# Per-token couplings of the first two FFN cycles taken from the feature-major coupling buffer by DMA instead of by extra TensorE outputs

A Trainium2 kernel in raw Bass, reviewed for correctness before it was run.

## The reference

~~~python
import numpy as np
import jax
import jax.numpy as jnp
def _softmax(x, axis=-1):
    return jax.nn.softmax(x, axis=axis)
def _gelu(x):
    return jax.nn.gelu(x, approximate=True)
def _silu(x):
    return jax.nn.silu(x)
def _sigmoid(x):
    return jax.nn.sigmoid(x)
def _layernorm(x, axis=-1, eps=1e-05):
    m = jnp.mean(x, axis=axis, keepdims=True)
    v = jnp.var(x, axis=axis, keepdims=True)
    return (x - m) / jnp.sqrt(v + eps)
def _scatter_add(tgt, idx, src, axis=0):
    return tgt.at[idx].add(src)
def _segment_sum(src, seg, n):
    return jax.ops.segment_sum(src, seg, n)
kernel_name = 'mk_xattn_ffn_d1_seqx_r4_727180'
def setup_inputs(seed: int=0):
    np.random.seed(seed)
    _w = jnp.asarray
    def _rec_inputs():
        import jax
        import jax.numpy as jnp
        _rk = jax.random.key(seed)
        x = 7.22e-05 + 1 * jax.random.normal(jax.random.fold_in(_rk, 1), (64, 256, 256), jnp.float32)
        _lenS = 256 - jax.random.randint(jax.random.fold_in(_rk, 7), (64,), 0, max(1, 256 // 4) + 1, jnp.int32)
        _lenS2 = 120 - jax.random.randint(jax.random.fold_in(_rk, 8), (64,), 0, max(1, 120 // 4) + 1, jnp.int32)
        _ctx_1024P = jax.random.normal(jax.random.fold_in(_rk, 11), (64, 16, 256), jnp.float32)
        _ctx_1024c = jax.random.dirichlet(jax.random.fold_in(_rk, 511), 0.3 * jnp.ones((16,), jnp.float32), (64, 120))
        _ctx_1024t = jnp.einsum('bsk,bkd->bsd', _ctx_1024c, _ctx_1024P)
        _ctx_1024t = _ctx_1024t * jax.lax.rsqrt(jnp.mean(jnp.square(_ctx_1024t)) + 1e-12) * 0.953939
        ctx_1024 = 4.13588e-05 + 0.999923 * (_ctx_1024t + 0.3 * jax.random.normal(jax.random.fold_in(_rk, 611), (64, 120, 256), jnp.float32))
        _validS = jnp.arange(256)[None, :] < _lenS[:, None]
        _validS2 = jnp.arange(120)[None, :] < _lenS2[:, None]
        _causal = jnp.tril(jnp.ones((256, 256), dtype=bool))
        mask_Bx1xS2_bk0 = jnp.logical_not(jnp.broadcast_to(_validS2[:, None, :], (64, 1, 120)))
        return (x, ctx_1024, mask_Bx1xS2_bk0)
    x, ctx_1024, mask_Bx1xS2_bk0 = _rec_inputs()
    def _L0_xattn_setup():
        import jax, jax.numpy as jnp
        import numpy as np
        B, S, E, H = (4, 512, 256, 16)
        DH = E // H
        def _make_heads(v, n_heads):
            b, n, e = v.shape
            return jnp.moveaxis(v.reshape(b, n, n_heads, e // n_heads), -2, 0)
        key = jax.random.key(seed)
        k1, k2, k3, k4, k5 = jax.random.split(key, 5)
        return {'query': jax.random.normal(k1, (B, S, E), dtype=jnp.float32), 'key': jax.random.normal(k2, (B, S, E), dtype=jnp.float32), 'value': jax.random.normal(k3, (B, S, E), dtype=jnp.float32), 'mask': jax.random.randint(k4, (B, 1, S), 0, 2).astype(bool), 'W_out': jax.random.normal(k5, (E, E), dtype=jnp.float32) / np.sqrt(E), 'scale': jnp.asarray(1.0, dtype=jnp.float32), 'log_C': jnp.asarray(np.log(10.0), dtype=jnp.float32)}
    _L0_xattn_all = _L0_xattn_setup()
    _L0_xattn_in = {k: v for k, v in _L0_xattn_all.items() if k in ('W_out', 'scale', 'log_C')}
    del _L0_xattn_all
    def _L0_ffn_setup():
        import jax, jax.numpy as jnp
        import numpy as np
        B, S, DIM = (4, 1024, 256)
        BASE_COUPLING = 0.1
        NUM_CYCLES = 3
        def _gelu(x):
            return jax.nn.gelu(x, approximate=False)
        def _coupling_net(h, w1, b1, w2, b2, w3, b3, w4, b4):
            h = _gelu(h @ w1 + b1)
            h = _gelu(h @ w2 + b2)
            h = _gelu(h @ w3 + b3)
            return jax.nn.sigmoid(h @ w4 + b4)
        def _global_net(h, w1, b1, w2, b2, w3, b3):
            h = _gelu(h @ w1 + b1)
            h = _gelu(h @ w2 + b2)
            return jax.nn.sigmoid(h @ w3 + b3)
        def _twist(x):
            o_r, o_i, p_r, p_i = jnp.split(x, 4, axis=-1)
            return jnp.concatenate([p_r, -p_i, -o_r, o_i], axis=-1)
        key = jax.random.key(seed)
        ks = jax.random.split(key, 9)
        d = DIM
        def w(k, fan_in, fan_out):
            return jax.random.normal(k, (fan_in, fan_out), dtype=jnp.float32) / np.sqrt(fan_in).astype(np.float32)
        inp = {'x': jax.random.normal(ks[0], (B, S, d), dtype=jnp.float32)}
        cn_dims = [(d, d), (d, d // 2), (d // 2, d // 4), (d // 4, 1)]
        for i, (a, b) in enumerate(cn_dims):
            inp[f'cn_w{i + 1}'] = w(ks[1 + i], a, b)
            inp[f'cn_b{i + 1}'] = jnp.zeros((b,), dtype=jnp.float32)
        gc_dims = [(d, d // 2), (d // 2, d // 4), (d // 4, 1)]
        for i, (a, b) in enumerate(gc_dims):
            inp[f'gc_w{i + 1}'] = w(ks[5 + i], a, b)
            inp[f'gc_b{i + 1}'] = jnp.zeros((b,), dtype=jnp.float32)
        inp['adaptive_range'] = jnp.full((1,), 0.2, dtype=jnp.float32)
        return inp
    _L0_ffn_all = _L0_ffn_setup()
    _L0_ffn_in = {k: v for k, v in _L0_ffn_all.items() if k in ('cn_w1', 'cn_b1', 'cn_w2', 'cn_b2', 'cn_w3', 'cn_b3', 'cn_w4', 'cn_b4', 'gc_w1', 'gc_b1', 'gc_w2', 'gc_b2', 'gc_w3', 'gc_b3', 'adaptive_range')}
    del _L0_ffn_all
    return {'x': x, 'ctx_1024': ctx_1024, 'mask_Bx1xS2_bk0': mask_Bx1xS2_bk0, 'L0_xattn_W_out': _L0_xattn_in['W_out'], 'L0_xattn_scale': _L0_xattn_in['scale'], 'L0_xattn_log_C': _L0_xattn_in['log_C'], 'L0_ffn_cn_w1': _L0_ffn_in['cn_w1'], 'L0_ffn_cn_b1': _L0_ffn_in['cn_b1'], 'L0_ffn_cn_w2': _L0_ffn_in['cn_w2'], 'L0_ffn_cn_b2': _L0_ffn_in['cn_b2'], 'L0_ffn_cn_w3': _L0_ffn_in['cn_w3'], 'L0_ffn_cn_b3': _L0_ffn_in['cn_b3'], 'L0_ffn_cn_w4': _L0_ffn_in['cn_w4'], 'L0_ffn_cn_b4': _L0_ffn_in['cn_b4'], 'L0_ffn_gc_w1': _L0_ffn_in['gc_w1'], 'L0_ffn_gc_b1': _L0_ffn_in['gc_b1'], 'L0_ffn_gc_w2': _L0_ffn_in['gc_w2'], 'L0_ffn_gc_b2': _L0_ffn_in['gc_b2'], 'L0_ffn_gc_w3': _L0_ffn_in['gc_w3'], 'L0_ffn_gc_b3': _L0_ffn_in['gc_b3'], 'L0_ffn_adaptive_range': _L0_ffn_in['adaptive_range']}
def reference(x, ctx_1024, mask_Bx1xS2_bk0, L0_xattn_W_out, L0_xattn_scale, L0_xattn_log_C, L0_ffn_cn_w1, L0_ffn_cn_b1, L0_ffn_cn_w2, L0_ffn_cn_b2, L0_ffn_cn_w3, L0_ffn_cn_b3, L0_ffn_cn_w4, L0_ffn_cn_b4, L0_ffn_gc_w1, L0_ffn_gc_b1, L0_ffn_gc_w2, L0_ffn_gc_b2, L0_ffn_gc_w3, L0_ffn_gc_b3, L0_ffn_adaptive_range):
    import jax
    import jax.numpy as jnp
    def _L0_xattn_ref(query, key, value, mask, W_out, scale, log_C):
        import jax, jax.numpy as jnp
        import numpy as np
        B, S, E, H = (4, 512, 256, 16)
        DH = E // H
        def _make_heads(v, n_heads):
            b, n, e = v.shape
            return jnp.moveaxis(v.reshape(b, n, n_heads, e // n_heads), -2, 0)
        q = _make_heads(query, H)
        k = _make_heads(key, H)
        v = _make_heads(value, H)
        d_k = q.shape[-1]
        u = jnp.einsum('hbqd,hbkd->hbqk', q, k) * scale / np.sqrt(d_k)
        logits = jnp.tanh(u) * jnp.exp(log_C)
        logits = jnp.where(mask, -jnp.inf, logits)
        attn = jax.nn.softmax(logits, axis=-1)
        out_heads = jnp.einsum('hbqk,hbkd->hbqd', attn, v)
        out = jnp.moveaxis(out_heads, 0, -2).reshape(query.shape)
        return out @ W_out.T
    def _L0_ffn_ref(x, cn_w1, cn_b1, cn_w2, cn_b2, cn_w3, cn_b3, cn_w4, cn_b4, gc_w1, gc_b1, gc_w2, gc_b2, gc_w3, gc_b3, adaptive_range):
        import jax, jax.numpy as jnp
        import numpy as np
        B, S, DIM = (4, 1024, 256)
        BASE_COUPLING = 0.1
        NUM_CYCLES = 3
        def _gelu(x):
            return jax.nn.gelu(x, approximate=False)
        def _coupling_net(h, w1, b1, w2, b2, w3, b3, w4, b4):
            h = _gelu(h @ w1 + b1)
            h = _gelu(h @ w2 + b2)
            h = _gelu(h @ w3 + b3)
            return jax.nn.sigmoid(h @ w4 + b4)
        def _global_net(h, w1, b1, w2, b2, w3, b3):
            h = _gelu(h @ w1 + b1)
            h = _gelu(h @ w2 + b2)
            return jax.nn.sigmoid(h @ w3 + b3)
        def _twist(x):
            o_r, o_i, p_r, p_i = jnp.split(x, 4, axis=-1)
            return jnp.concatenate([p_r, -p_i, -o_r, o_i], axis=-1)
        global_context = x.mean(axis=1, keepdims=True)
        gf = _global_net(global_context, gc_w1, gc_b1, gc_w2, gc_b2, gc_w3, gc_b3)
        out = x
        for _ in range(NUM_CYCLES):
            tf = _coupling_net(out, cn_w1, cn_b1, cn_w2, cn_b2, cn_w3, cn_b3, cn_w4, cn_b4)
            combined = 0.7 * gf + 0.3 * tf
            coupling = BASE_COUPLING + adaptive_range * (combined - 0.5) * 2.0
            out = out + coupling * _twist(out)
        return out
    x = x + _L0_xattn_ref(_layernorm(x, axis=-1), ctx_1024, ctx_1024, mask_Bx1xS2_bk0, L0_xattn_W_out, L0_xattn_scale, L0_xattn_log_C)
    x = x + _L0_ffn_ref(_layernorm(x, axis=-1), L0_ffn_cn_w1, L0_ffn_cn_b1, L0_ffn_cn_w2, L0_ffn_cn_b2, L0_ffn_cn_w3, L0_ffn_cn_b3, L0_ffn_cn_w4, L0_ffn_cn_b4, L0_ffn_gc_w1, L0_ffn_gc_b1, L0_ffn_gc_w2, L0_ffn_gc_b2, L0_ffn_gc_w3, L0_ffn_gc_b3, L0_ffn_adaptive_range)
    return x
_drawn_inputs = setup_inputs
def setup_inputs(seed=0):
    import zlib
    import numpy as np
    out = dict(_drawn_inputs(seed))
    spreads = {'L0_ffn_cn_b1': (0.0, 2.0),
     'L0_ffn_cn_b2': (0.0, 2.0),
     'L0_ffn_cn_b3': (0.0, 2.0),
     'L0_ffn_gc_b1': (0.0, 0.8),
     'L0_ffn_gc_b2': (0.0, 2.0)}
    factors = {'L0_ffn_cn_w1': 8.0,
     'L0_ffn_cn_w2': 8.0,
     'L0_ffn_cn_w3': 6.771,
     'L0_ffn_cn_w4': 7.833,
     'L0_ffn_gc_w1': 6.431,
     'L0_ffn_gc_w2': 6.558,
     'L0_ffn_gc_w3': 4.946}
    for name, (base, spread) in spreads.items():
        noise = np.random.default_rng([zlib.crc32(name.encode()), seed]).standard_normal(out[name].shape)
        drawn = base * np.exp(spread * noise) if base else spread * noise
        out[name] = jnp.asarray(drawn.astype(out[name].dtype))
    for name, factor in factors.items():
        out[name] = (out[name] * factor).astype(out[name].dtype)
    return out
~~~

## The kernel before

This version passed the check below.

Parts that the change does not touch are left out, as marked.

~~~python
from contextlib import ExitStack
import concourse.bass as bass
from concourse import mybir
ALU = mybir.AluOpType
ACT = mybir.ActivationFunctionType
AX = mybir.AxisListType
F32 = mybir.dt.float32
F16 = mybir.dt.float16
U8 = mybir.dt.uint8
P = 128
EPS = 1e-5
MASKED = -1e30
EXP_ROOM = 64.0
F_SCALE = 256.0
W_SCALE = 256.0
TINY = 1e-30
def xattn_ffn_kernel(nc, x, ctx, mask, W_out, scale, log_C,
                     cn_w1, cn_b1, cn_w2, cn_b2, cn_w3, cn_b3, cn_w4, cn_b4,
                     gc_w1, gc_b1, gc_w2, gc_b2, gc_w3, gc_b3, adaptive_range, out):
    NB, S, E = x.shape
    KEYS = ctx.shape[1]
    H, DH = 16, 16
    TT = S // P
    EK = E // P
    HALF = H // 2
    GROUPS4 = 4
    ROWS = 2 * DH
    HG = 4
    NG = H // HG
    SLOT = 2 * DH
    M2, M3 = cn_w2.shape[1], cn_w3.shape[1]
    G1, G2 = gc_w1.shape[1], gc_w2.shape[1]
    GROUP = 8
    CB = 2
    CT = CB * S
    CHUNKS = GROUP // CB
    CYCLES = 3
    PASSES = CYCLES * CHUNKS
    UPDATES = (CYCLES - 1) * CHUNKS
    LAG = 3
    XR = 16
    NLOAD = 4
    BANK = 512
    NGROUPS = NB // GROUP
    with ExitStack() as stack:
        def sb(name, shape, dt=F32):
            return stack.enter_context(nc.sbuf_tensor(name, shape, dt))
        def sem(name):
            return stack.enter_context(nc.semaphore(name))
# ... lines 50 to 109 left out
        v_t = sb("v_t", [P, EK, GROUP * S])
        f_sum = sb("f_sum", [P, EK, GROUP])
        h1 = sb("h1", [P, 2, EK, CT])
        h2 = sb("h2", [P, 2, CT])
        h3 = sb("h3", [P, 2, S])
        coup = sb("coup", [P, 2, CT])
        move_u = sb("move_u", [P, EK, CT])
        move_v = sb("move_v", [P, EK, CT])
        w1, w1_twist, wo_in = move_u[:, :, 0:E], move_u[:, :, E:2 * E], move_v[:, :, 0:E]
        f_hl = sb("f_hl", [P, 2, 2, EK, CT], F16)
        gh1 = sb("gh1", [P, GROUP])
        gh2 = sb("gh2", [P, GROUP])
        gth = sb("gth", [P, GROUP])
        c_batch = sb("c_batch", [P, GROUP])
        GT = TT * GROUP
        tok_th = sb("tok_th", [P, CYCLES, GT])
        tok_c = sb("tok_c", [P, CYCLES, GT])
        c12 = sb("c12", [P, GT])
        co_a2 = sb("co_a2", [P, GT])
        co_b2 = sb("co_b2", [P, GT])
        c3b2 = sb("c3b2", [P, GT])
        c3a2 = sb("c3a2", [P, GT])
        co_a3 = sb("co_a3", [P, GT])
        co_b3 = sb("co_b3", [P, GT])
        a3_r = sb("a3_r", [P, GT])
        b3_r = sb("b3_r", [P, GT])
        x_fac = sb("x_fac", [P, GT])
        x_add = sb("x_add", [P, GT])
        twisted = sb("twisted", [P, 2, TT, E])
        ps = stack.enter_context(nc.psum_tensor("ps", [P, 8, BANK], F32))
        ps_flat = ps[:].rearrange("p b n -> p (b n)")
        SCORE_BANK = 0
        PV_BANKS = (4, 5)
        TR_BANK = 6
        X_BANK = 7
        U_BANKS, V_BANKS = (0, 1), (2, 3)
        L2_BANKS = (4, 5)
        L3_BANK = TR_BANK
        SMALL_AT = S
        TOKEN_AT = S + 32
# ... lines 150 to 181 left out
        s_stats2, s_mv2, s_rstd2, s_fhat = sem("s_stats2"), sem("s_mv2"), sem("s_rstd2"), sem("s_fhat")
        s_ftr = sem("s_ftr")
        s_ft = sem("s_ft")
        s_l1 = sem("s_l1")
        s_fhi, s_flo = sem("s_fhi"), sem("s_flo")
        s_uv = sem("s_uv")
        s_h1 = sem("s_h1")
        s_l2, s_h2 = sem("s_l2"), sem("s_h2")
        s_l3, s_h3 = sem("s_l3"), sem("s_h3")
        s_l4, s_th = sem("s_l4"), sem("s_th")
        s_coup = sem("s_coup")
        s_mvu, s_upd = sem("s_mvu"), sem("s_upd")
        s_mvv, s_vupd = sem("s_mvv"), sem("s_vupd")
        s_ztok = sem("s_ztok")
        s_ttok = sem("s_ttok")
        s_coef = sem("s_coef")
        s_tw, s_fac = sem("s_tw"), sem("s_fac")
        s_glob, s_gact, s_gcs = sem("s_glob"), sem("s_gact"), sem("s_gcs")
        s_res = sem("s_res")
        COEFS = 13
        HALVES_AT = (3, 5)
        N_PARITY, N_MASK, N_BIAS, N_MAX, N_WO, N_ROW, N_SPREAD, N_SPLIT = 2, 3, 6, 11, 17, 18, 19, 28
        block = stack.enter_context(nc.Block())
        def col(ap):
            return ap.rearrange("(p a) -> p a", a=1)
        weight_loads = [
            (wo_in, W_out.rearrange("(k p) f -> p k f", p=P)),
            (w1, cn_w1.rearrange("(k p) f -> p k f", p=P)),
            (w2[:], cn_w2.rearrange("(k p) f -> p k f", p=P)),
            (w3[:], cn_w3),
            (w4col[0:M3, :], cn_w4), (w4col[M3:P, :], cn_w4),
# ... lines 213 to 220 left out
        ]
        scalar_loads = [(scal[:, n:n + 1], one.partition_broadcast(P))
                        for n, one in enumerate((scale, log_C, cn_b4, gc_b3, adaptive_range))]
        weight_loads += scalar_loads[2:]
        n_weights = 16 * len(weight_loads)
# ... lines 226 to 235 left out
        def paired(p):
            return p >= CHUNKS - 1
        def slot_of(p):
            return p // CHUNKS, p % CHUNKS
        @block.sync
        def _(eng):
# ... lines 242 to 244 left out
            def load(b):
                if b >= XR:
                    eng.wait_ge(s_st[b % XR], 16 * (b // XR))
                if b >= NLOAD:
                    eng.wait_ge(s_stats, 2 * (b - NLOAD + 1))
                eng.dma_start(xy[:, b % XR, :], x[b].rearrange("(p t) e -> p (t e)", t=TT)) \
                   .then_inc(s_ldx[b % NLOAD], 16)
                if b >= NLOAD:
                    eng.wait_ge(s_ktr, b - NLOAD + 1)
                    eng.wait_ge(s_va, b - NLOAD + 1)
                eng.dma_start(cbuf[:, b % NLOAD, :], ctx[b]).then_inc(s_ldc[b % NLOAD], 16)
            def store(b):
                eng.wait_ge(s_res, 2 * (b + 1))
                eng.dma_start(out[b].rearrange("(p t) e -> p (t e)", t=TT), xy[:, b % XR, :]) \
                   .then_inc(s_st[b % XR], 16)
            late = []
            for kind, i in slots():
                if kind != "attention":
                    late = list(range(i * GROUP, (i + 1) * GROUP))
                    continue
                for b in late[:1]:
                    store(b)
                late = late[1:]
                if i == -2:
                    load(0)
                    load(1)
                    load(2)
                    for dst, src in weight_loads:
                        eng.dma_start(dst, src).then_inc(s_w, 16)
                elif 0 <= i + 4 < NB and i >= -1:
                    load(i + 4)
            for b in late:
                store(b)
            for n in range(XR):
                eng.wait_ge(s_st[n], 16 * (NB // XR))
        @block.gpsimd
        def _(eng):
# ... lines 282 to 292 left out
            def query_hat(b):
                eng.wait_ge(s_mv, 2 * (b + 1))
                eng.tensor_scalar(var1[:, b % 2, :], mv1[:, b % 2, :, 1], EPS, None, ALU.add).then_inc(s_var, 1)
                eng.tensor_scalar(neg1[:, b % 2, :], mv1[:, b % 2, :, 0], -1.0, None, ALU.mult).then_inc(s_neg1, 1)
                eng.wait_ge(s_var, b + 1)
# ... lines 298 to 302 left out
                for t in range(TT):
                    eng.tensor_scalar(q_hat[:, b % 2, t, :], xy[:, b % XR, t * E:(t + 1) * E],
                                      neg1[:, b % 2, t:t + 1], rstd1[:, b % 2, t:t + 1],
                                      ALU.add, ALU.mult).then_inc(s_qhat, 1)
            def values(b):
                eng.wait_ge(s_ldc[b % NLOAD], 16 * (b // NLOAD + 1))
# ... lines 309 to 312 left out
            def norm_2(b):
                at = b % XR
                eng.wait_ge(s_mv2, 2 * (b + 1))
                eng.tensor_scalar(var2[:, b % 2, :], mv2[:, b % 2, :, 1], EPS, None, ALU.add).then_inc(s_var2, 1)
                eng.tensor_scalar(neg2[:, at, :], mv2[:, b % 2, :, 0], -1.0, None, ALU.mult).then_inc(s_neg2, 1)
                eng.wait_ge(s_var2, b + 1)
                eng.tensor_tensor(rstd2[:, at, :], var2[:, b % 2, :], minus_half[:], ALU.pow).then_inc(s_rstd2, 1)
                eng.wait_ge(s_neg2, b + 1)
                if b:
                    eng.wait_ge(s_ftr, b)
                eng.wait_ge(s_rstd2, b + 1)
                for t in range(TT):
                    eng.tensor_scalar(f_hat[:, t, :], xy[:, at, t * E:(t + 1) * E],
                                      neg2[:, at, t:t + 1], rstd2[:, at, t:t + 1],
                                      ALU.add, ALU.mult).then_inc(s_fhat, 1)
            def coefficients(g):
                done = COEFS * g
                eng.wait_ge(s_ttok, g + 1)
                eng.wait_ge(s_gcs, g + 1)
                eng.wait_ge(s_tw, TT * GROUP * g)
                eng.wait_ge(s_fac, TT * GROUP * g)
                first = g * GROUP % XR
                def step(needs, out, *args, scalar=False):
                    nonlocal count
                    eng.wait_ge(s_coef, done + needs)
                    (eng.tensor_scalar if scalar else eng.tensor_tensor)(out, *args).then_inc(s_coef, 1)
                    count += 1
                count = 0
                by_batch = c_batch[:].unsqueeze(1).to_broadcast([P, CYCLES * TT, GROUP])
                all_c = tok_c[:].rearrange("p c (t b) -> p (c t) b", b=GROUP)
                deviation = rstd2[:, first:first + GROUP, :].rearrange("p b t -> p t b")
                neg_mean = neg2[:, first:first + GROUP, :].rearrange("p b t -> p t b")
                def tb(buf):
                    return buf[:].rearrange("p (t b) -> p t b", b=GROUP)
                c1, c2, c3 = (tok_c[:, n, :] for n in range(CYCLES))
                step(0, tok_c[:].rearrange("p c a -> p (c a)"),
                     tok_th[:].rearrange("p c a -> p (c a)"), c_tok[:, 0:1], 1.0, ALU.mult, ALU.mult,
                     scalar=True)
                step(1, all_c, all_c, by_batch, ALU.add)
                step(2, c12[:], c1, c2, ALU.mult)
                step(2, co_b2[:], c1, c2, ALU.add)
                step(3, co_a2[:], c12[:], -1.0, 1.0, ALU.mult, ALU.add, scalar=True)
                step(4, c3b2[:], c3, co_b2[:], ALU.mult)
                step(5, c3a2[:], c3, co_a2[:], ALU.mult)
                step(6, co_a3[:], co_a2[:], c3b2[:], ALU.subtract)
                step(7, co_b3[:], co_b2[:], c3a2[:], ALU.add)
                step(8, tb(a3_r), tb(co_a3), deviation, ALU.mult)
                step(9, tb(b3_r), tb(co_b3), deviation, ALU.mult)
                step(10, x_fac[:], a3_r[:], 1.0, None, ALU.add, scalar=True)
                step(10, tb(x_add), tb(a3_r), neg_mean, ALU.mult)
                assert count == COEFS
            def factors(b):
                eng.wait_ge(s_coef, COEFS * (b // GROUP + 1))
                if b >= 2:
                    eng.wait_ge(s_res, 2 * (b - 1))
                for t in range(TT):
                    one = t * GROUP + b % GROUP
                    eng.tensor_scalar(twisted[:, b % 2, t, :], xy[:, b % XR, t * E:(t + 1) * E],
                                      neg2[:, b % XR, t:t + 1], b3_r[:, one:one + 1],
                                      ALU.add, ALU.mult).then_inc(s_tw, 1)
                for t in range(TT):
                    one = t * GROUP + b % GROUP
                    eng.wait_ge(s_tw, TT * b + t + 1)
                    eng.tensor_scalar(xy[:, b % XR, t * E:(t + 1) * E], xy[:, b % XR, t * E:(t + 1) * E],
                                      x_fac[:, one:one + 1], x_add[:, one:one + 1],
                                      ALU.mult, ALU.add).then_inc(s_fac, 1)
            def low_half(g, chunk):
                number = CHUNKS * g + chunk
# ... lines 381 to 408 left out
        def _(eng):
# ... lines 410 to 416 left out
            def attention_constants():
# ... lines 418 to 420 left out
                eng.wait_ge(s_act0, 1)
                eng.tensor_scalar(shift[:], clip[:], -EXP_ROOM, 0.0, ALU.add, ALU.max).then_inc(s_vec0, 1)
                eng.wait_ge(s_pe0, 1)
                eng.wait_ge(s_vec0, 5)
                eng.tensor_scalar(exp_bias[:], banks(TR_BANK)[0:KEYS, 0:NB], MASKED, shift[0:KEYS, 0:1],
                                  ALU.mult, ALU.subtract).then_inc(s_vec0, 1)
            def weight_constants():
# ... lines 428 to 432 left out
                eng.tensor_scalar(neg_sign[:], sign[:], -1.0, None, ALU.mult).then_inc(s_vec0, 1)
                eng.tensor_reduce(w_max[:], w1, AX.XY, ALU.max, apply_absolute_value=True).then_inc(s_vec0, 1)
                eng.tensor_scalar(g3rep[0:G2, :], ones[0:G2, :], g3col[0:G2, 0:1], None, ALU.mult).then_inc(s_vec0, 1)
                eng.wait_ge(s_vec0, 7)
                eng.tensor_scalar(w4rep[0:M3, 0, :], ones[0:M3, :], w4col[0:M3, 0:1], None, ALU.mult).then_inc(s_vec0, 1)
                eng.tensor_scalar(w4rep[M3:P, 1, :], ones[M3:P, :], w4col[M3:P, 0:1], None, ALU.mult).then_inc(s_vec0, 1)
                eng.tensor_scalar(c_tok[:], scal[:, 4:5], 0.3, None, ALU.mult).then_inc(s_vec0, 1)
                eng.tensor_scalar(c_glob[:], scal[:, 4:5], 0.7, None, ALU.mult).then_inc(s_vec0, 1)
                eng.wait_ge(s_pe0, 2)
# ... lines 442 to 474 left out
            def queries_out(b):
                eng.wait_ge(s_qtr, b + 1)
                if b >= 2:
                    eng.wait_ge(s_score, 2 * (b - 1))
                eng.tensor_copy(q_t[:, b % 2].rearrange("p k q -> p (k q)"), banks(TR_BANK)).then_inc(s_qt, 1)
            def keys_out(b):
                eng.wait_ge(s_ktr, b + 1)
                eng.tensor_tensor(k_t[:, b % 2].rearrange("p o k n -> p o (k n)"),
                                  banks(TR_BANK)[:, 0:EK * KEYS].unsqueeze(1).to_broadcast([P, 2, EK * KEYS]),
                                  parity[:].unsqueeze(2).to_broadcast([P, 2, EK * KEYS]), ALU.mult).then_inc(s_kt, 1)
            def attn_out(b, n):
                eng.wait_ge(s_pv, 2 * b + n + 1)
# ... lines 487 to 490 left out
            def divide(b):
# ... lines 492 to 499 left out
                eng.tensor_tensor(o_tok[:].rearrange("p t (h d) -> p t h d", d=DH), heads[:, :, :, 0:DH],
                                  inv_sum[:].unsqueeze(3).to_broadcast([P, TT, H, DH]), ALU.mult).then_inc(s_otok, 1)
            def attn_features(b):
                eng.wait_ge(s_oftr, b + 1)
# ... lines 504 to 506 left out
            def residual(b):
                eng.wait_ge(s_proj, TT * (b + 1))
                eng.tensor_tensor(xy[:, b % XR, :], xy[:, b % XR, :], banks(X_BANK), ALU.add).then_inc(s_y, 1)
            def stats_2(b):
                eng.wait_ge(s_y, b + 1)
# ... lines 512 to 521 left out
            def high_half(g, chunk):
                number = CHUNKS * g + chunk
                eng.wait_ge(s_ft, 2 * (g * GROUP + (chunk + 1) * CB))
                if number >= 2:
                    eng.wait_ge(s_l1, 2 * EK * (number - 1))
                eng.tensor_copy(f_hl[:, number % 2, 0], f_t[:, :, chunk * CT:(chunk + 1) * CT]).then_inc(s_fhi, 1)
            def couple(g, p):
                turn, chunk = UPDATES * g + p, slot_of(p)[1]
                eng.wait_ge(s_th, turn + 1)
                eng.wait_ge(s_gcs, g + 1)
                for b in range(CB):
                    c = coup[:, turn % 2, b * S:(b + 1) * S]
                    eng.tensor_scalar(c, c, c_tok[:, 0:1], c_batch[:, chunk * CB + b:chunk * CB + b + 1],
                                      ALU.mult, ALU.add).then_inc(s_coup, 1)
            def update_both(g, p):
                chunk = slot_of(p)[1]
                turn, number = UPDATES * g + p, CHUNKS * g + chunk
                tok = slice(chunk * CT, (chunk + 1) * CT)
                eng.wait_ge(s_coup, CB * (turn + 1))
                eng.wait_ge(s_uv, 2 * EK * (number + 1))
                eng.wait_ge(s_upd, EK * turn)
                eng.wait_ge(s_vupd, EK * number)
                for m in range(EK):
                    eng.tensor_tensor(move_u[:, m, :], v_t[:, m, tok], coup[:, turn % 2, :], ALU.mult) \
                       .then_inc(s_mvu, 1)
                    eng.tensor_tensor(move_v[:, m, :], f_t[:, m, tok], coup[:, turn % 2, :], ALU.mult) \
                       .then_inc(s_mvv, 1)
                    eng.wait_ge(s_mvu, EK * turn + m + 1)
                    eng.wait_ge(s_mvv, EK * number + m + 1)
                    eng.tensor_tensor(f_t[:, m, tok], f_t[:, m, tok], move_u[:, m, :], ALU.add).then_inc(s_upd, 1)
                for m in range(EK):
                    eng.tensor_tensor(v_t[:, m, tok], v_t[:, m, tok], move_v[:, m, :], ALU.subtract) \
                       .then_inc(s_vupd, 1)
            def update_u(g, p):
                chunk = slot_of(p)[1]
                turn, number = UPDATES * g + p, CHUNKS * g + chunk
                tok = slice(chunk * CT, (chunk + 1) * CT)
                eng.wait_ge(s_coup, CB * (turn + 1))
                eng.wait_ge(s_vupd, EK * (number + 1))
                eng.wait_ge(s_h1, EK * (PASSES * g + p + 1))
                eng.wait_ge(s_upd, EK * turn)
                for m in range(EK):
                    eng.tensor_tensor(move_u[:, m, :], v_t[:, m, tok], coup[:, turn % 2, :], ALU.mult) \
                       .then_inc(s_mvu, 1)
                for m in range(EK):
                    eng.wait_ge(s_mvu, EK * turn + m + 1)
                    eng.tensor_tensor(f_t[:, m, tok], f_t[:, m, tok], move_u[:, m, :], ALU.add).then_inc(s_upd, 1)
            def twist_source(b):
                eng.wait_ge(s_tw, TT * b)
                eng.wait_ge(s_coef, COEFS * NGROUPS)
                eng.wait_ge(s_res, 2 * (b - 1))
                for t in range(TT):
                    one = t * GROUP + b % GROUP
                    eng.tensor_scalar(twisted[:, b % 2, t, :], xy[:, b % XR, t * E:(t + 1) * E],
                                      neg2[:, b % XR, t:t + 1], b3_r[:, one:one + 1],
                                      ALU.add, ALU.mult).then_inc(s_tw, 1)
            def combine(b):
                eng.wait_ge(s_fac, TT * (b + 1))
# ... lines 580 to 582 left out
                other = twisted[:, b % 2].rearrange("p t (a q) -> p t a q", q=q)
                eng.tensor_tensor(y[:, :, 0:4:3, :], y[:, :, 0:4:3, :], other[:, :, 2:0:-1, :], ALU.add).then_inc(s_res, 1)
                eng.tensor_tensor(y[:, :, 1:3, :], y[:, :, 1:3, :], other[:, :, 3::-3, :], ALU.subtract).then_inc(s_res, 1)
            late, early = [], None
            for kind, i in slots():
# ... lines 588 to 619 left out
                else:
# ... lines 621 to 625 left out
                    eng.wait_ge(s_gact, 3 * (i + 1))
                    eng.wait_ge(s_coef, COEFS * i)
                    eng.tensor_scalar(c_batch[:], gth[:], c_glob[:, 0:1], 0.1, ALU.mult, ALU.add).then_inc(s_gcs, 1)
                    for p in range(CHUNKS):
                        couple(i, p)
# ... lines 631 to 639 left out
        def _(eng):
            eng.wait_ge(s_scal, 32)
            eng.activation(clip[:], scal[:, 1:2], ACT.Exp).then_inc(s_act0, 1)
            def tanh(b, n):
# ... lines 644 to 646 left out
                eng.activation(probs[:, b % 2, n * HALF:(n + 1) * HALF, :].rearrange("k h q -> k (h q)"),
                               banks(SCORE_BANK, 4)[0:KEYS, :], ACT.Tanh, scale=u_scale[0:KEYS, 0:1]).then_inc(s_tanh, 1)
            def exp(b, n):
                eng.wait_ge(s_tanh, 2 * b + n + 1)
                p = probs[:, b % 2, n * HALF:(n + 1) * HALF, :].rearrange("k h q -> k (h q)")
                eng.activation(p, p, ACT.Exp, scale=clip[0:KEYS, 0:1], bias=exp_bias[:, b:b + 1]).then_inc(s_exp, 1)
            def features(b):
                eng.wait_ge(s_ftr, b + 1)
                if b >= GROUP:
                    g, chunk = b // GROUP, b % GROUP // CB
                    eng.wait_ge(s_h1, EK * (PASSES * (g - 1) + (CYCLES - 1) * CHUNKS + chunk + 1))
                    eng.wait_ge(s_glob, 3 * g)
                at = b % GROUP
                for k in range(EK):
                    eng.activation(f_t[:, k, at * S:(at + 1) * S], banks(TR_BANK)[:, k * S:(k + 1) * S],
                                   ACT.Identity, scale=F_SCALE, accum_out=f_sum[:, k, at:at + 1]).then_inc(s_ft, 1)
            def gelu1(g, p):
                (cyc, chunk), n = slot_of(p), PASSES * g + p
                if n >= 2:
                    eng.wait_ge(s_l2, n - 1)
                for m in range(EK):
                    if cyc == 0:
# ... lines 669 to 671 left out
                        source, by = banks(U_BANKS[m]), uv_scale[:, 0:1]
                    else:
                        eng.wait_ge(s_upd, EK * (UPDATES * g + p - CHUNKS) + m + 1)
                        source, by = f_t[:, m, chunk * CT:(chunk + 1) * CT], 1.0
                    eng.activation(h1[:, p % 2, m, :], source, ACT.Gelu, bias=b1[:, m:m + 1], scale=by) \
                       .then_inc(s_h1, 1)
            def twisted_out(g, chunk):
# ... lines 679 to 681 left out
                if g:
                    eng.wait_ge(s_upd, EK * (UPDATES * (g - 1) + CHUNKS + chunk + 1))
                for m in range(EK):
                    eng.wait_ge(s_l1, 2 * EK * number + m + 1)
                    eng.activation(v_t[:, m, tok], banks(V_BANKS[m]), ACT.Identity, scale=uv_scale[:, 0:1]) \
                       .then_inc(s_uv, 1)
            def straight_out(g, chunk):
                number = CHUNKS * g + chunk
                tok = slice(chunk * CT, (chunk + 1) * CT)
                eng.wait_ge(s_flo, number + 1)
                for m in range(EK):
                    eng.wait_ge(s_l1, 2 * EK * number + EK + m + 1)
                    eng.activation(f_t[:, m, tok], banks(U_BANKS[m]), ACT.Identity, scale=uv_scale[:, 0:1]) \
                       .then_inc(s_uv, 1)
            def gelu2(g, p):
                n = PASSES * g + p
                eng.wait_ge(s_l2, n + 1)
                if n >= 2:
                    eng.wait_ge(s_l3, n - 1)
                eng.activation(h2[:, p % 2, :], banks(L2_BANKS[p % 2]), ACT.Gelu, bias=b2[:, 0:1]).then_inc(s_h2, 1)
            def gelu3(g, p):
                n = PASSES * g + p
                eng.wait_ge(s_l3, n + 1)
                if n >= 2:
                    eng.wait_ge(s_ztok, n - 1)
                eng.activation(h3[:, p % 2, :], banks(L3_BANK)[:, 0:S], ACT.Gelu, bias=b3[:, 0:1]).then_inc(s_h3, 1)
            def tanh4(g, p):
                turn = UPDATES * g + p
                eng.wait_ge(s_l4, turn + 1)
                if turn >= 2:
                    eng.wait_ge(s_mvu, EK * (turn - 1))
                    before, cyc_before = (turn - 2) // UPDATES, (turn - 2) % UPDATES // CHUNKS
                    if cyc_before == 0:
                        eng.wait_ge(s_mvv, EK * (CHUNKS * before + (turn - 2) % UPDATES + 1))
                source = ps[:, L4_PAIR[0]:L4_PAIR[1] + 1, 0:S] if paired(p) else ps[:, L4_BANK, :].rearrange("p (b s) -> p b s", b=CB)
                eng.activation(coup[:, turn % 2, :].rearrange("p (b s) -> p b s", b=CB), source, ACT.Tanh, scale=0.5,
                               bias=half_b4[:, 0:1]).then_inc(s_th, 1)
            def token_tanh(g):
                eng.wait_ge(s_ztok, PASSES * (g + 1))
                eng.wait_ge(s_coef, COEFS * g)
                eng.activation(tok_th[:].rearrange("p c a -> p (c a)"),
                               banks(TR_BANK)[:, TOKEN_AT:TOKEN_AT + CYCLES * GT], ACT.Tanh, scale=0.5,
                               bias=half_b4[:, 0:1]).then_inc(s_ttok, 1)
            def x_part(b):
                eng.wait_ge(s_coef, COEFS * NGROUPS)
                eng.wait_ge(s_tw, TT * (b + 1))
                eng.wait_ge(s_fac, TT * b)
                for t in range(TT):
                    one = t * GROUP + b % GROUP
                    here = xy[:, b % XR, t * E:(t + 1) * E]
                    eng.activation(here, here, ACT.Identity, scale=x_fac[:, one:one + 1],
                                   bias=x_add[:, one:one + 1]).then_inc(s_fac, 1)
            eng.wait_ge(s_vec0, N_BIAS)
            for kind, i in slots():
                if kind == "attention":
                    first = i >= GROUP + LAG and (i - LAG) % GROUP == 0
                    last = i >= LAG and (i - LAG + 1) % GROUP == 0
# ... lines 739 to 747 left out
                    if last and i < NB:
                        exp(i, 1)
                else:
                    glob = banks(TR_BANK)[:, SMALL_AT:SMALL_AT + 3 * GROUP]
                    twisted_out(i, 0)
                    gelu1(i, 0)
                    straight_out(i, 0)
                    eng.wait_ge(s_glob, 3 * i + 1)
                    eng.activation(gh1[:], glob[:, 0:GROUP], ACT.Gelu, bias=gb1[:, 0:1], scale=1.0 / (S * F_SCALE)) \
                       .then_inc(s_gact, 1)
                    for p in range(CHUNKS):
# ... lines 759 to 798 left out
        def _(eng):
            eng.wait_ge(s_pool0, 3)
            eng.wait_ge(s_vec0, N_MASK)
            eng.transpose(banks(TR_BANK)[0:KEYS, 0:NB], mask_f[:], ident[0:NB, 0:NB]).then_inc(s_pe0, 1)
            def transpose_w_out():
                eng.wait_ge(s_w, n_weights)
# ... lines 805 to 813 left out
            def largest_spread():
                eng.wait_ge(s_pool0, 7)
                eng.wait_ge(s_vec0, N_ROW)
                eng.matmul(banks(X_BANK)[:, 0:1], ones[0:1, :], w_row[:], start=True, stop=True).then_inc(s_pe0, 1)
            def queries(b):
                eng.wait_ge(s_qhat, 2 * (b + 1))
# ... lines 820 to 839 left out
            def scores(b, n):
                eng.wait_ge(s_qt, b + 1)
                eng.wait_ge(s_kt, b + 1)
                if n == 0 and after_ffn(b):
                    eng.wait_ge(s_th, UPDATES * groups_before(b))
                    eng.wait_ge(s_uv, 2 * EK * CHUNKS * groups_before(b))
                elif 2 * b + n:
# ... lines 847 to 854 left out
            def weighted_values(b, n):
                eng.wait_ge(s_exp, 2 * b + n + 1)
                eng.wait_ge(s_va, b + 1)
                if after_ffn(b + 1):
                    eng.wait_ge(s_h2, PASSES * groups_before(b + 1) - 1 + n)
                elif b:
                    eng.wait_ge(s_otok, b)
# ... lines 862 to 875 left out
            def attn_to_features(b):
# ... lines 877 to 881 left out
                if after_ffn(b + 2):
                    eng.wait_ge(s_th, UPDATES * groups_before(b + 2))
                for k in range(EK):
                    for t in range(TT):
# ... lines 886 to 906 left out
            PRODUCTS = [(w, f, k) for w, f in ((0, 0), (0, 1), (1, 0)) for k in range(EK)]
# ... lines 908 to 921 left out
            def layer1_straight(g, chunk):
                number = CHUNKS * g + chunk
                halves = f_hl[:, number % 2]
                for m in range(EK):
                    if chunk:
                        eng.wait_ge(s_h1, EK * (PASSES * g + chunk - 1) + m + 1)
                        eng.wait_ge(s_uv, 2 * EK * (number - 1) + EK + m + 1)
                    for n, (w, f, k) in enumerate(PRODUCTS):
# ... lines 930 to 932 left out
            def layer2(g, p):
                n = PASSES * g + p
                bank = L2_BANKS[p % 2]
                if p >= 2:
                    eng.wait_ge(s_h2, n - 1)
                else:
                    eng.wait_ge(s_otok, min(GROUP * g + GROUP + LAG - 1, NB))
                for k in range(EK):
# ... lines 941 to 943 left out
            def layer3(g, p):
                n = PASSES * g + p
                eng.wait_ge(s_h2, n + 1)
                eng.wait_ge(s_h3, n)
                eng.wait_ge(s_gact, 3 * (g + 1))
                for b in range(CB):
                    last = eng.matmul(banks(L3_BANK)[b * M3:(b + 1) * M3, 0:S], w3[:],
                                      h2[:, p % 2, b * S:(b + 1) * S], start=True, stop=True,
                                      tile_position=(0, b * M3))
                last.then_inc(s_l3, 1)
            def layer4(g, p):
                turn = UPDATES * g + p
                eng.wait_ge(s_h3, PASSES * g + p + 1)
                if p == 0:
                    eng.wait_ge(s_y, min(GROUP * g + GROUP + LAG - 2, NB))
                else:
                    eng.wait_ge(s_th, turn)
                if paired(p):
                    eng.wait_ge(s_uv, 2 * EK * CHUNKS * (g + 1))
                for b in range(CB):
                    rows = slice(b * M3, (b + 1) * M3)
                    if paired(p):
                        last = eng.matmul(banks(L4_PAIR[b])[:, 0:S], w4rep[rows, b, :], h3[rows, p % 2, :],
                                          start=True, stop=True, tile_position=(b * M3, 0))
                    else:
                        last = eng.matmul(banks(L4_BANK)[:, b * S:(b + 1) * S], w4rep[:, b, :], h3[:, p % 2, :],
                                          start=True, stop=True)
                last.then_inc(s_l4, 1)
            def token_output(g, p):
                (cyc, chunk), n = slot_of(p), PASSES * g + p
                eng.wait_ge(s_h3, n + 1)
                for t in range(TT):
                    at = TOKEN_AT + (cyc * TT + t) * GROUP + chunk * CB
                    last = eng.matmul(banks(TR_BANK)[:, at:at + CB], h3[:, p % 2, t * P:(t + 1) * P],
                                      w4rep[:, :, 0], start=True, stop=True)
                last.then_inc(s_ztok, 1)
            def global_net(g, layer):
                dst = banks(TR_BANK)[:, SMALL_AT:SMALL_AT + 3 * GROUP]
                if layer == 0:
                    eng.wait_ge(s_ft, 2 * (g + 1) * GROUP)
                    for k in range(EK):
                        last = eng.matmul(dst[:, 0:GROUP], g1[:, k, :], f_sum[:, k, :], start=(k == 0), stop=(k == EK - 1))
                else:
                    eng.wait_ge(s_gact, 3 * g + layer)
                    if layer == 1:
                        last = eng.matmul(dst[0:G2, GROUP:2 * GROUP], g2[:], gh1[:], start=True, stop=True)
                    else:
                        last = eng.matmul(dst[:, 2 * GROUP:3 * GROUP], g3rep[0:G2, :], gh2[0:G2, :],
                                          start=True, stop=True)
                last.then_inc(s_glob, 1)
            early = None
            for kind, i in slots():
# ... lines 996 to 1022 left out
                        transpose_w_out()
                    if i == 1:
                        largest_beside()
                else:
                    early = i * GROUP + GROUP + LAG
                    layer1_twisted(i, 0)
                    layer1_straight(i, 0)
                    global_net(i, 0)
                    for p in range(CHUNKS):
                        if p + 1 < CHUNKS:
                            layer1_twisted(i, p + 1)
                        if p == 0:
                            global_net(i, 1)
                        if p >= 1:
                            layer4(i, p - 1)
                            token_output(i, p - 1)
                        layer2(i, p)
                        if p + 1 < CHUNKS:
                            if p == 0:
                                global_net(i, 2)
                            layer1_straight(i, p + 1)
                            layer3(i, p)
                    layer2(i, CHUNKS)
                    layer3(i, CHUNKS - 1)
                    for p in range(CHUNKS + 1, PASSES + 2):
                        if p == PASSES and early < NB:
                            scores(early, 0)
                        if p - 2 < UPDATES:
                            layer4(i, p - 2)
                        if UPDATES < p < PASSES:
                            layer2(i, p)
                        token_output(i, p - 2)
                        if p - 1 < PASSES:
                            layer3(i, p - 1)
                        if p <= UPDATES:
                            layer2(i, p)
_INS = ['x', 'ctx_1024', 'mask_Bx1xS2_bk0', 'L0_xattn_W_out', 'L0_xattn_scale', 'L0_xattn_log_C',
        'L0_ffn_cn_w1', 'L0_ffn_cn_b1', 'L0_ffn_cn_w2', 'L0_ffn_cn_b2', 'L0_ffn_cn_w3', 'L0_ffn_cn_b3',
        'L0_ffn_cn_w4', 'L0_ffn_cn_b4', 'L0_ffn_gc_w1', 'L0_ffn_gc_b1', 'L0_ffn_gc_w2', 'L0_ffn_gc_b2',
        'L0_ffn_gc_w3', 'L0_ffn_gc_b3', 'L0_ffn_adaptive_range']
def kernel(**inputs):
    import numpy as _np
    import concourse.bacc as _bacc
    from concourse import mybir as _mybir
    from concourse.bass_utils import run_bass_kernel_spmd as _run
    nc = _bacc.Bacc("TRN2", target_bir_lowering=False, num_devices=1)
    arrays, args = {}, []
    for name in _INS:
# ... lines 1071 to 1073 left out
        args.append(nc.dram_tensor(f"in_{name}_dram", a.shape, _mybir.dt.from_np(a.dtype), kind="ExternalInput").ap())
    shape = tuple(inputs['x'].shape)
    args.append(nc.dram_tensor("out_0_dram", shape, _mybir.dt.float32, kind="ExternalOutput").ap())
# ... lines 1077 to 1080 left out
~~~

## The change

The first two cycles already compute the full coupling, replicated over all partitions, in `coup`. Instead of recomputing it token-major with small matmuls and a wider tanh, the sync queue copies row 0 of `coup` into the columns of `tok_c`, 128 tokens per DMA. Only the third cycle keeps `token_output` and `token_tanh`. This takes 16 small matmuls per group off TensorE, and a new semaphore `s_row` tells Pool when the rows have landed and ScalarE when a `coup` slot may be overwritten.

~~~diff
--- before.py
+++ after.py
@@ -121,9 +121,9 @@
         gh2 = sb("gh2", [P, GROUP])
         gth = sb("gth", [P, GROUP])
         c_batch = sb("c_batch", [P, GROUP])
         GT = TT * GROUP
-        tok_th = sb("tok_th", [P, CYCLES, GT])
+        tok_th = sb("tok_th", [P, GT])
         tok_c = sb("tok_c", [P, CYCLES, GT])
         c12 = sb("c12", [P, GT])
         co_a2 = sb("co_a2", [P, GT])
         co_b2 = sb("co_b2", [P, GT])
@@ -193,8 +193,9 @@
         s_mvu, s_upd = sem("s_mvu"), sem("s_upd")
         s_mvv, s_vupd = sem("s_mvv"), sem("s_vupd")
         s_ztok = sem("s_ztok")
         s_ttok = sem("s_ttok")
+        s_row = sem("s_row")
         s_coef = sem("s_coef")
         s_tw, s_fac = sem("s_tw"), sem("s_fac")
         s_glob, s_gact, s_gcs = sem("s_glob"), sem("s_gact"), sem("s_gcs")
         s_res = sem("s_res")
@@ -256,11 +257,22 @@
             def store(b):
                 eng.wait_ge(s_res, 2 * (b + 1))
                 eng.dma_start(out[b].rearrange("(p t) e -> p (t e)", t=TT), xy[:, b % XR, :]) \
                    .then_inc(s_st[b % XR], 16)
+            def coupling_rows(g):
+                if g:
+                    eng.wait_ge(s_coef, COEFS * g)
+                for p in range(UPDATES):
+                    (cyc, chunk), turn = slot_of(p), UPDATES * g + p
+                    eng.wait_ge(s_coup, CB * (turn + 1))
+                    for b in range(CB):
+                        for t in range(TT):
+                            one, at = t * GROUP + chunk * CB + b, b * S + t * P
+                            eng.dma_start(tok_c[:, cyc, one:one + 1], coup[0:1, turn % 2, at:at + P]).then_inc(s_row, 16)
             late = []
             for kind, i in slots():
                 if kind != "attention":
+                    coupling_rows(i)
                     late = list(range(i * GROUP, (i + 1) * GROUP))
                     continue
                 for b in late[:1]:
                     store(b)
@@ -327,8 +339,9 @@
                                       ALU.add, ALU.mult).then_inc(s_fhat, 1)
             def coefficients(g):
                 done = COEFS * g
                 eng.wait_ge(s_ttok, g + 1)
+                eng.wait_ge(s_row, 16 * CB * TT * UPDATES * (g + 1))
                 eng.wait_ge(s_gcs, g + 1)
                 eng.wait_ge(s_tw, TT * GROUP * g)
                 eng.wait_ge(s_fac, TT * GROUP * g)
                 first = g * GROUP % XR
@@ -337,19 +350,17 @@
                     eng.wait_ge(s_coef, done + needs)
                     (eng.tensor_scalar if scalar else eng.tensor_tensor)(out, *args).then_inc(s_coef, 1)
                     count += 1
                 count = 0
-                by_batch = c_batch[:].unsqueeze(1).to_broadcast([P, CYCLES * TT, GROUP])
-                all_c = tok_c[:].rearrange("p c (t b) -> p (c t) b", b=GROUP)
+                by_batch = c_batch[:].unsqueeze(1).to_broadcast([P, TT, GROUP])
+                last_c = tok_c[:, CYCLES - 1, :].rearrange("p (t b) -> p t b", b=GROUP)
                 deviation = rstd2[:, first:first + GROUP, :].rearrange("p b t -> p t b")
                 neg_mean = neg2[:, first:first + GROUP, :].rearrange("p b t -> p t b")
                 def tb(buf):
                     return buf[:].rearrange("p (t b) -> p t b", b=GROUP)
                 c1, c2, c3 = (tok_c[:, n, :] for n in range(CYCLES))
-                step(0, tok_c[:].rearrange("p c a -> p (c a)"),
-                     tok_th[:].rearrange("p c a -> p (c a)"), c_tok[:, 0:1], 1.0, ALU.mult, ALU.mult,
-                     scalar=True)
-                step(1, all_c, all_c, by_batch, ALU.add)
+                step(0, c3, tok_th[:], c_tok[:, 0:1], 1.0, ALU.mult, ALU.mult, scalar=True)
+                step(1, last_c, last_c, by_batch, ALU.add)
                 step(2, c12[:], c1, c2, ALU.mult)
                 step(2, co_b2[:], c1, c2, ALU.add)
                 step(3, co_a2[:], c12[:], -1.0, 1.0, ALU.mult, ALU.add, scalar=True)
                 step(4, c3b2[:], c3, co_b2[:], ALU.mult)
@@ -701,27 +712,32 @@
                 eng.activation(h2[:, p % 2, :], banks(L2_BANKS[p % 2]), ACT.Gelu, bias=b2[:, 0:1]).then_inc(s_h2, 1)
             def gelu3(g, p):
                 n = PASSES * g + p
                 eng.wait_ge(s_l3, n + 1)
-                if n >= 2:
-                    eng.wait_ge(s_ztok, n - 1)
+                if p < 2:
+                    if g:
+                        eng.wait_ge(s_ztok, CHUNKS * g)
+                elif p - 2 < UPDATES:
+                    eng.wait_ge(s_l4, UPDATES * g + p - 1)
+                else:
+                    eng.wait_ge(s_ztok, CHUNKS * g + p - 1 - UPDATES)
                 eng.activation(h3[:, p % 2, :], banks(L3_BANK)[:, 0:S], ACT.Gelu, bias=b3[:, 0:1]).then_inc(s_h3, 1)
             def tanh4(g, p):
                 turn = UPDATES * g + p
                 eng.wait_ge(s_l4, turn + 1)
                 if turn >= 2:
                     eng.wait_ge(s_mvu, EK * (turn - 1))
+                    eng.wait_ge(s_row, 16 * CB * TT * (turn - 1))
                     before, cyc_before = (turn - 2) // UPDATES, (turn - 2) % UPDATES // CHUNKS
                     if cyc_before == 0:
                         eng.wait_ge(s_mvv, EK * (CHUNKS * before + (turn - 2) % UPDATES + 1))
                 source = ps[:, L4_PAIR[0]:L4_PAIR[1] + 1, 0:S] if paired(p) else ps[:, L4_BANK, :].rearrange("p (b s) -> p b s", b=CB)
                 eng.activation(coup[:, turn % 2, :].rearrange("p (b s) -> p b s", b=CB), source, ACT.Tanh, scale=0.5,
                                bias=half_b4[:, 0:1]).then_inc(s_th, 1)
             def token_tanh(g):
-                eng.wait_ge(s_ztok, PASSES * (g + 1))
+                eng.wait_ge(s_ztok, CHUNKS * (g + 1))
                 eng.wait_ge(s_coef, COEFS * g)
-                eng.activation(tok_th[:].rearrange("p c a -> p (c a)"),
-                               banks(TR_BANK)[:, TOKEN_AT:TOKEN_AT + CYCLES * GT], ACT.Tanh, scale=0.5,
+                eng.activation(tok_th[:], banks(TR_BANK)[:, TOKEN_AT:TOKEN_AT + GT], ACT.Tanh, scale=0.5,
                                bias=half_b4[:, 0:1]).then_inc(s_ttok, 1)
             def x_part(b):
                 eng.wait_ge(s_coef, COEFS * NGROUPS)
                 eng.wait_ge(s_tw, TT * (b + 1))
@@ -969,12 +985,12 @@
                         last = eng.matmul(banks(L4_BANK)[:, b * S:(b + 1) * S], w4rep[:, b, :], h3[:, p % 2, :],
                                           start=True, stop=True)
                 last.then_inc(s_l4, 1)
             def token_output(g, p):
-                (cyc, chunk), n = slot_of(p), PASSES * g + p
+                chunk, n = slot_of(p)[1], PASSES * g + p
                 eng.wait_ge(s_h3, n + 1)
                 for t in range(TT):
-                    at = TOKEN_AT + (cyc * TT + t) * GROUP + chunk * CB
+                    at = TOKEN_AT + t * GROUP + chunk * CB
                     last = eng.matmul(banks(TR_BANK)[:, at:at + CB], h3[:, p % 2, t * P:(t + 1) * P],
                                       w4rep[:, :, 0], start=True, stop=True)
                 last.then_inc(s_ztok, 1)
             def global_net(g, layer):
@@ -1034,9 +1050,8 @@
                         if p == 0:
                             global_net(i, 1)
                         if p >= 1:
                             layer4(i, p - 1)
-                            token_output(i, p - 1)
                         layer2(i, p)
                         if p + 1 < CHUNKS:
                             if p == 0:
                                 global_net(i, 2)
@@ -1050,9 +1065,10 @@
                         if p - 2 < UPDATES:
                             layer4(i, p - 2)
                         if UPDATES < p < PASSES:
                             layer2(i, p)
-                        token_output(i, p - 2)
+                        if p - 2 >= UPDATES:
+                            token_output(i, p - 2)
                         if p - 1 < PASSES:
                             layer3(i, p - 1)
                         if p <= UPDATES:
                             layer2(i, p)
~~~

## The check

The check is the build for the chip, then a run in the instruction-level simulator with its race detector on. The run must end, and the outputs must be finite and agree with the reference within bounds. The ways it can end:

A. it passes
B. a data race: two accesses to the same memory (SBUF, PSUM or DRAM) that nothing orders, a PSUM bank conflict among them
C. a semaphore race: a wait that different increments can meet, or an increment or clear that is not ordered with a wait and can change what the wait sees
D. deadlock or hang: instructions wait on each other for ever, whether the build finds the cycle, the simulator stops, or the run times out
E. NaN or inf turns up in an output or on the way
F. wrong values: finite, but they differ from the reference by more than the check allows
G. a read of memory that was never written or still holds another tile's data, or an access out of bounds
H. the build refuses the kernel: no space, an operand or instruction that the hardware rules do not allow, or a check of the builder such as low-precision accumulation
I. the chip stops the program with an error

## The review, before the run

**Values and indices.** Column `b*S + t*P + p` of a chunk is token (p, t) of batch b, the order `token_output` reads through `h3[:, p % 2, t * P:(t + 1) * P]`. The destination `one = t * GROUP + chunk * CB + b` matches the `(t b)` layout of `tok_c`. After `couple`, `coup` holds `c_tok * tanh + c_batch`, so skipping the scale and add for c1 and c2 is right. All partitions hold the same row because `w4rep` is replicated. Safe.

**Pool steps.** There are still 13 `step` calls, so `COEFS` holds. Steps 0 and 1 now touch only c3, and step 2 still waits for both.

**`h3` reuse in `gelu3`.**
- For p = 2..9, `UPDATES*g + p - 1` is the count after `layer4(p-2)`.
- For p = 10 and 11, `CHUNKS*g + p - 1 - UPDATES` gives 4g+1 and 4g+2, the token outputs of passes 8 and 9.
- For p < 2, `CHUNKS * g` covers the previous group's passes 10 and 11.

All are correct.

**PSUM `TR_BANK`.** Token outputs of passes 8..11 write 2 × 2 columns each, 16 = GT in all, exactly what `token_tanh` reads. `token_output` still waits on `s_h3`, so it does not meet `gelu3` in the bank.

**`tok_c` reuse.** Group g's DMAs wait on `s_coef >= COEFS * g`, after the last reader of the previous group. The Pool wait of 512·(g+1) on `s_row` is unambiguous: no DMA of group g+1 can be issued before `coefficients(g)` ends.

**Sync queue progress.** ScalarE now depends on sync inside the FFN. Before `coupling_rows(g)`, sync must finish the last store of group g-1 and one load. The matching combine and values calls sit in lines not shown. The old order already held later loads behind the stores, and no cycle is visible. A small hang risk remains.

**DMA form.** The source is `[1, 128]` and the destination `[128, 1]`. Element counts agree and the last dimension is contiguous, but every other DMA shown appears to pass matching shapes. A builder refusal is possible.

**`coup` reuse, the least trusted place.** `tanh4(turn)` overwrites `coup[:, turn % 2]`, which the four DMAs of turn-2 read. Its guard is `eng.wait_ge(s_row, 16 * CB * TT * (turn - 1))`. Every coupling DMA increments the same `s_row`.

Take turn = 2. The wait is for 64, meant to be the four DMAs of turn 0. Sync issues turn 1's four DMAs as soon as `s_coup >= 4`, which needs only `tanh4(1)` and `couple(1)`. Both can finish before ScalarE reaches `tanh4(2)`. Sync never waits for turn 0's DMAs before issuing turn 1's.

Up to eight DMAs, worth 128 counts, can then be in flight on one semaphore. The value 64 can come from three DMAs of turn 0 and one of turn 1, or from partial engine completions. The Trainium skill's DMA page says completion is not FIFO per issuing engine, and asks for one semaphore per in-flight slot. The other `tanh4` waits do not help: `s_mvu` and `s_mvv` cover only VectorE's reads, and `s_l4` covers TensorE. The same overlap repeats at most later turns.

The rest of the kernel avoids this pattern: `s_ldx[b % NLOAD]`, `s_ldc[b % NLOAD]` and `s_st[b % XR]` are split per slot, and `s_w` is waited on at its full total. `s_row` is the only DMA semaphore shown with a partial-count wait while later increments can be in flight. Two semaphores indexed by `turn % 2` would close it, since turn+2's DMAs follow `tanh4(turn+2)`.

Values would probably come out right in the simulator's timing, so a failure would come from the race detector. It could instead report the consequence, a ScalarE write against a DMA read of `coup`. It would pass if the detector takes one queue's DMAs as completing in order.

Chances: A 0.22, B 0.11, C 0.50, D 0.06, E 0.01, F 0.02, G 0.01, H 0.06, I 0.01.

Forecast: C

## The result

The version failed with a semaphore race.

~~~text
SemaphoreRace: Activation (I-7533) waits for semaphore $180 s_row >= 64, which can be met by SP (I-138) (incremented it to 16), SP (I-139) (incremented it to 32), SP (I-140) (incremented it to 48), SP (I-141) (incremented it to 64) and also by SP (I-143) (incremented it to 80), SP (I-144) (incremented it to 96), SP (I-145) (incremented it to 112), SP (I-146) (incremented it to 128): on hardware the wait may pass after either.
~~~

## The repair

A later version passed the same check. Against the failing version:

~~~diff
--- before.py
+++ after.py
@@ -188,19 +188,19 @@
         s_h1 = sem("s_h1")
         s_l2, s_h2 = sem("s_l2"), sem("s_h2")
         s_l3, s_h3 = sem("s_l3"), sem("s_h3")
         s_l4, s_th = sem("s_l4"), sem("s_th")
         s_coup = sem("s_coup")
         s_mvu, s_upd = sem("s_mvu"), sem("s_upd")
         s_mvv, s_vupd = sem("s_mvv"), sem("s_vupd")
         s_ztok = sem("s_ztok")
         s_ttok = sem("s_ttok")
-        s_row = sem("s_row")
+        s_row = [sem(f"s_row{n}") for n in range(2)]
         s_coef = sem("s_coef")
         s_tw, s_fac = sem("s_tw"), sem("s_fac")
         s_glob, s_gact, s_gcs = sem("s_glob"), sem("s_gact"), sem("s_gcs")
         s_res = sem("s_res")
         COEFS = 13
         HALVES_AT = (3, 5)
         N_PARITY, N_MASK, N_BIAS, N_MAX, N_WO, N_ROW, N_SPREAD, N_SPLIT = 2, 3, 6, 11, 17, 18, 19, 28
         block = stack.enter_context(nc.Block())
         def col(ap):
@@ -261,19 +261,20 @@
             def coupling_rows(g):
                 if g:
                     eng.wait_ge(s_coef, COEFS * g)
                 for p in range(UPDATES):
                     (cyc, chunk), turn = slot_of(p), UPDATES * g + p
                     eng.wait_ge(s_coup, CB * (turn + 1))
                     for b in range(CB):
                         for t in range(TT):
                             one, at = t * GROUP + chunk * CB + b, b * S + t * P
-                            eng.dma_start(tok_c[:, cyc, one:one + 1], coup[0:1, turn % 2, at:at + P]).then_inc(s_row, 16)
+                            eng.dma_start(tok_c[:, cyc, one:one + 1], coup[0:1, turn % 2, at:at + P]) \
+                               .then_inc(s_row[turn % 2], 16)
             late = []
             for kind, i in slots():
                 if kind != "attention":
                     coupling_rows(i)
                     late = list(range(i * GROUP, (i + 1) * GROUP))
                     continue
                 for b in late[:1]:
                     store(b)
                 late = late[1:]
@@ -334,19 +335,20 @@
                     eng.wait_ge(s_ftr, b)
                 eng.wait_ge(s_rstd2, b + 1)
                 for t in range(TT):
                     eng.tensor_scalar(f_hat[:, t, :], xy[:, at, t * E:(t + 1) * E],
                                       neg2[:, at, t:t + 1], rstd2[:, at, t:t + 1],
                                       ALU.add, ALU.mult).then_inc(s_fhat, 1)
             def coefficients(g):
                 done = COEFS * g
                 eng.wait_ge(s_ttok, g + 1)
-                eng.wait_ge(s_row, 16 * CB * TT * UPDATES * (g + 1))
+                for parity_row in s_row:
+                    eng.wait_ge(parity_row, 16 * CB * TT * (UPDATES // 2) * (g + 1))
                 eng.wait_ge(s_gcs, g + 1)
                 eng.wait_ge(s_tw, TT * GROUP * g)
                 eng.wait_ge(s_fac, TT * GROUP * g)
                 first = g * GROUP % XR
                 def step(needs, out, *args, scalar=False):
                     nonlocal count
                     eng.wait_ge(s_coef, done + needs)
                     (eng.tensor_scalar if scalar else eng.tensor_tensor)(out, *args).then_inc(s_coef, 1)
                     count += 1
@@ -720,19 +722,19 @@
                     eng.wait_ge(s_l4, UPDATES * g + p - 1)
                 else:
                     eng.wait_ge(s_ztok, CHUNKS * g + p - 1 - UPDATES)
                 eng.activation(h3[:, p % 2, :], banks(L3_BANK)[:, 0:S], ACT.Gelu, bias=b3[:, 0:1]).then_inc(s_h3, 1)
             def tanh4(g, p):
                 turn = UPDATES * g + p
                 eng.wait_ge(s_l4, turn + 1)
                 if turn >= 2:
                     eng.wait_ge(s_mvu, EK * (turn - 1))
-                    eng.wait_ge(s_row, 16 * CB * TT * (turn - 1))
+                    eng.wait_ge(s_row[turn % 2], 16 * CB * TT * (turn // 2))
                     before, cyc_before = (turn - 2) // UPDATES, (turn - 2) % UPDATES // CHUNKS
                     if cyc_before == 0:
                         eng.wait_ge(s_mvv, EK * (CHUNKS * before + (turn - 2) % UPDATES + 1))
                 source = ps[:, L4_PAIR[0]:L4_PAIR[1] + 1, 0:S] if paired(p) else ps[:, L4_BANK, :].rearrange("p (b s) -> p b s", b=CB)
                 eng.activation(coup[:, turn % 2, :].rearrange("p (b s) -> p b s", b=CB), source, ACT.Tanh, scale=0.5,
                                bias=half_b4[:, 0:1]).then_inc(s_th, 1)
             def token_tanh(g):
                 eng.wait_ge(s_ztok, CHUNKS * (g + 1))
                 eng.wait_ge(s_coef, COEFS * g)
~~~

## Why

**The lines.** The change gives every coupling DMA one semaphore: `eng.dma_start(tok_c[:, cyc, one:one + 1], coup[0:1, turn % 2, at:at + P]).then_inc(s_row, 16)`. It then guards the reuse of a `coup` slot with a partial count of that semaphore, in `tanh4`: `eng.wait_ge(s_row, 16 * CB * TT * (turn - 1))`.

**The arithmetic.** `CB` is 2 and `TT` is 256 / 128 = 2, so each turn issues four DMAs worth 64 counts. The wait for 64 is therefore the one at turn 2, which is about to overwrite `coup[:, 0]`. It is meant to say that the four DMAs of turn 0, which read that slot, are done.

The tool's counts match. I-138 to I-141 take `s_row` to 16, 32, 48 and 64, so they are the first four coupling DMAs, turn 0. I-143 to I-146 take it on to 80 through 128, so they are the four of turn 1.

**The order of events.** Sync issues turn 1's DMAs once `eng.wait_ge(s_coup, CB * (turn + 1))` sees 4. That follows from `tanh4` and `couple` of turn 1, both of which can precede `tanh4` of turn 2. Sync does not wait for turn 0's DMAs in between.

Eight DMAs can thus be outstanding on one semaphore when ScalarE waits for 64. Issue order on one queue is not completion order, so the 64 can include counts from turn 1 while a DMA of turn 0 is unfinished. The message says this: the wait "can be met by" the first four "and also by" the next four. The other waits in `tanh4` count TensorE and VectorE work, not these DMA reads.

**What the repair does.** These lines remove the fault:

- `s_row = [sem(f"s_row{n}") for n in range(2)]` and `.then_inc(s_row[turn % 2], 16)` give each `coup` slot its own semaphore.
- `eng.wait_ge(s_row[turn % 2], 16 * CB * TT * (turn // 2))` counts only earlier DMAs of the same slot: 64 for turns 2 and 3, 128 for turns 4 and 5.

At turn 2 only turn 0 can have incremented `s_row[0]`. Turn 2's DMAs wait for `s_coup` to reach 6, which needs `couple` of turn 2, which waits for `s_th` from this same `tanh4`. The same argument holds for every later turn. The wait can be met in one way only, and it now proves that the DMA reads of the slot are done. This is a cure, not a silencing.

The Pool lines, `for parity_row in s_row:` with `UPDATES // 2`, follow from the split. `UPDATES` is 8, so each parity gets 4 × 64 = 256 counts per group. The old Pool wait for 512·(g+1) was not the fault: it asks for everything issued so far, and group g+1's DMAs wait for `s_coef` to reach `COEFS * (g + 1)`.

The repair leaves the rest of the change untouched: the indices, `gelu3`, `token_output`, `token_tanh`, the Pool steps and the DMA shapes. All of it passed in the later version.

**Not settled.** The tool reports the ambiguous wait. It does not show that `coup` was overwritten under a DMA read, or that any output was wrong. Only the turn 2 wait is named; that later turns of the group share the fault follows from the code.

## On a chip

It could do harm: the Trainium skill's DMA page reports stale data on trn2 when two DMAs in flight shared a semaphore, because engines that run ahead on the later DMA fill the count. Here an SDMA engine that lags could still be reading turn 0's row when `tanh4` of turn 2 overwrites it, leaving wrong values in `tok_c`. No chip run is shown, and how often the engines would drift that far apart is unknown.

## The review in hindsight

The review was right in cause and letter. The deciding step was to ask what else can increment `s_row` at the moment of the wait, with real numbers: "Take turn = 2. The wait is for 64" followed by "Sync never waits for turn 0's DMAs before issuing turn 1's". The tool's message names that wait value and those two sets of four DMAs.

Comparing `s_row` with `s_ldx[b % NLOAD]`, `s_ldc[b % NLOAD]` and `s_st[b % XR]` also helped, since the kernel splits its other shown multi-buffer DMA semaphores by slot. The proposed cure, two semaphores indexed by `turn % 2`, is the repair that passed. It separated the Pool wait from the faulty one correctly.

Its other worries, a builder refusal of the `[1, 128]` to `[128, 1]` copy and a hang of the sync queue, did not come true: the repaired version keeps that copy and the order of the sync queue, and it passes. Its remark that values would probably come out right in the simulator is not shown either way.

## What to carry to other kernels

When a change adds DMAs that read a rotating buffer, list every DMA that may be outstanding on the semaphore when the buffer's next writer waits. If a later DMA can already have been issued, and its issuer did not wait for the earlier ones in between, a partial count does not say which DMA finished, even on one queue. Give each slot its own semaphore, and check that the slot's next DMAs can be issued only after the wait. A wait for the total of all DMAs issued so far does not have this ambiguity while the next ones on that semaphore are held back until it has passed; check that they are.
